# A change to a kernel

A Trainium2 kernel in raw Bass. Each change is traced through the code before it is run; then its result is given, and at the end why.

## The inputs

The reference program's inputs, by name, type and shape:

~~~text
x: float32 [16, 128, 256]
ctx_2048: float32 [16, 128, 256]
g_xattn: float32 [2]
g_ffn: float32 [2]
L0_xattn_Wq: float32 [256, 256]
L0_xattn_bq: float32 [256]
L0_xattn_Wkv: float32 [256, 512]
L0_xattn_bkv: float32 [512]
L0_xattn_Wp: float32 [256, 256]
L0_xattn_bp: float32 [256]
L0_ffn_w_norm: float32 [256]
L0_ffn_w_router: float32 [256, 32]
L0_ffn_w_gate: float32 [32, 256, 176]
L0_ffn_w_up: float32 [32, 256, 176]
L0_ffn_w_down: float32 [32, 176, 256]
L0_ffn_sw_gate: float32 [256, 704]
L0_ffn_sw_up: float32 [256, 704]
L0_ffn_sw_down: float32 [704, 256]
L0_ffn_w_shared_gate: float32 [256, 1]
L1_xattn_time_decay: float32 [256]
L1_xattn_time_first: float32 [256]
L1_ffn_gate_w: float32 [256, 8]
L1_ffn_w_gate: float32 [8, 256, 176]
L1_ffn_w_up: float32 [8, 256, 176]
L1_ffn_w_down: float32 [8, 176, 256]
L1_ffn_sw_gate: float32 [256, 352]
L1_ffn_sw_up: float32 [256, 352]
L1_ffn_sw_down: float32 [352, 256]
~~~

## The kernel

This version passes the check below. Parts that the changes do not touch are left out, as marked.

~~~python
from contextlib import ExitStack
import numpy as np
import concourse.bass as bass
from concourse import mybir
ALU = mybir.AluOpType
ACT = mybir.ActivationFunctionType
AX = mybir.AxisListType
F32 = mybir.dt.float32
BF16 = mybir.dt.bfloat16
F16 = mybir.dt.float16
U8 = mybir.dt.uint8
I8 = mybir.dt.int8
# ... lines 13 to 15 left out
P = 128
# ... lines 17 to 20 left out
def program(nc, a, out, stop=None):
    x, ctx_in = a["x"], a["ctx_2048"]
    B, T, C = x.shape
    NT = B
    NTOK = NT * T
    H = 16
    HD = C // H
    CK = C // P
# ... lines 29 to 32 left out
    FS0 = a["L0_ffn_sw_gate"].shape[1]
# ... lines 34 to 37 left out
    NG = NT // G
# ... lines 39 to 48 left out
    with ExitStack() as whole:
        def sem(name):
            return whole.enter_context(nc.semaphore(name))
        def buffers(stack):
            return lambda name, shape, dt=F32: stack.enter_context(nc.sbuf_tensor(name, shape, dt))
        sb = buffers(whole)
        bank = whole.enter_context(nc.psum_tensor("bank", [P, 8, 512], F32))
# ... lines 56 to 81 left out
        s_wf, s_wn, s_wr = sem("ffn0_weights_then_answers_loaded"), sem("ffn0_norm_then_answers_loaded"), sem("ffn0_router_then_answers_loaded")
        s_kept = sem("rows_kept")
        WID0 = [P] * (FS0 // P) + ([FS0 % P] if FS0 % P else [])
        NW0 = len(WID0)
# ... lines 86 to 88 left out
        late_sems = ("turned_outputs", "outputs_copied", "projections", "projections_added", "group_statistics", "deviations",
                     "rows_normalised", "offsets_ready", "turned_rows", "rows_copied", "router_products", "logits_copied", "exponents_ready",
                     "router_exponentials", "choices_marked", "places_counted", "places_taken", "destinations_ready", "residuals_ready",
                     "slots_numbered", "slots_marked", "table_products", "rows_chosen", "gate_products", "gates_passed", "up_products", "hidden_ready", "shared_answers", "shared_answers_added",
                     "vector_steps", "scale_logs", "groups_combined")
        sm_ = {n: sem("f0_" + n) for n in late_sems}
        mix_sems = ("pool_steps", "fades_spread", "starts_ready", "numbers_ready", "destinations_ready", "rows_copied", "keys_normalised",
                    "keys_turned", "mixed_ready", "mixed_turned", "rows_normalised", "rows_turned", "exponentials", "mixed_added",
                    "logits_copied", "router_products", "choices_marked", "places_taken", "places_counted", "places_copied", "counts_ready",
                    "logs", "first_statistics", "first_scales", "first_offsets", "second_statistics", "second_scales", "second_offsets",
# ... lines 99 to 101 left out
        s_td = sem("decay_weights_then_answers_loaded")
# ... lines 103 to 106 left out
        NW1 = len(WID1)
        xT = sb("xT", [P, CK, NTOK])
# ... lines 109 to 113 left out
        before, every = sb("before", [P, P], BF16), sb("every", [P, P], BF16)
# ... lines 115 to 122 left out
        with ExitStack() as attention:
# ... lines 124 to 158 left out
            def half(n):
                return slice(KB * (n % 2), KB * (n % 2) + KB)
# ... lines 161 to 165 left out
            group_index = {n: i for i, (n0, k) in enumerate(group_of) for n in range(n0, n0 + k)}
            tile_end = {last_reduction(NBLOCK * (H * (t + 1) + BEHIND + 1) + LEAD): t for t in range(NT)}
            keys_split_in, queries_split_in = ((0, 1), (1, 1), (1, 2), (0, 3)), ((0, 2), (1, 3), (0, 4), (1, 4))
            def fill_maxima(pe, block, count):
                for b in range(block, min(block + count, NBLK)):
# ... lines 171 to 182 left out
                    if k == 2 and b >= 12:
                        pe.wait_ge(s_q2[t % 2], 32 * (t // 2 + 1))
                        q, rows = query2[:, t % 2, h, :], slice(0, P)
# ... lines 186 to 240 left out
            def router(pe, g):
# ... lines 242 to 244 left out
                for k in range(G):
                    t = g * G + k
                    for c in range(CK):
                        mm = pe.matmul(bank[:, 2, k * (E0 + 1):(k + 1) * (E0 + 1)], xT[:, c, t * P:(t + 1) * P], wrt[:, c, :],
# ... lines 249 to 326 left out
            def offsets(ve, g):
                s = slice(g * G, (g + 1) * G)
# ... lines 329 to 334 left out
            def normalise(ve, g):
                s = slice(g * G, (g + 1) * G)
# ... lines 337 to 368 left out
            def attention_vector(ve):
# ... lines 370 to 379 left out
                ve.wait_ge(s_td, 32)
# ... lines 381 to 396 left out
            def deviations(ac, g):
                s = slice(g * G, (g + 1) * G)
# ... lines 399 to 415 left out
            def pad_queries(sp, t):
                for parity in range(2):
                    rows = slice(KB * parity, KB * parity + KB)
# ... lines 419 to 465 left out
            with ExitStack() as prepare:
                sp_ = buffers(prepare)
                ctx_sb = xT[:].rearrange("p c n -> p (c n)").rearrange("p (t c) -> p t c", c=C)
                vint = xT[:].rearrange("p c n -> p (c n)").bitcast(BF16)[:, 0:CK * NTOK].rearrange("p (c n) -> p c n", c=CK)
# ... lines 470 to 484 left out
                def counted(*events):
                    return {event: n + 1 for n, event in enumerate(events)}
# ... lines 487 to 516 left out
                def prepare_sync(sp):
# ... lines 518 to 537 left out
                    with nc.allow_non_contiguous_dma(reason="256 biases or weights, one per partition, and one column"):
# ... lines 539 to 543 left out
                        sp.dma_start(wnp[:], a["L0_ffn_w_norm"].rearrange("(c p) -> p c", p=P)).then_inc(s_wn, 16)
                        sp.dma_start(wrt[:, :, E0:E0 + 1], a["L0_ffn_w_shared_gate"].rearrange("(c p) n -> p c n", p=P)).then_inc(s_wr, 16)
                        sp.dma_start(decay[:], a["L1_xattn_time_decay"].rearrange("(c p) -> p c", p=P)).then_inc(s_td, 16)
                        sp.dma_start(u_first[:], a["L1_xattn_time_first"].rearrange("(c p) -> p c", p=P)).then_inc(s_td, 16)
                    sp.dma_start(wrt[:, :, 0:E0], a["L0_ffn_w_router"].rearrange("(c p) n -> p c n", p=P)).then_inc(s_wr, 16)
# ... lines 549 to 566 left out
                def prepare_tensor(pe):
# ... lines 568 to 613 left out
                    def read(event):
                        pe.wait_ge(s_prep_vector, vector_count[event])
                    def copied(event):
                        pe.wait_ge(s_prep_scalar, scalar_count[event])
# ... lines 618 to 671 left out
                def prepare_vector(ve):
# ... lines 673 to 681 left out
                    def inverses(g0, g1):
                        s = slice(g0 * G, g1 * G)
# ... lines 684 to 714 left out
                    def split_last():
                        buffer = split[keys_split_in[3][0]]
                        ve.wait_ge(s_prep_scalar, scalar_count["middle parts", 3])
                        for k in range(G):
                            n = slice(k * H, (k + 1) * H)
# ... lines 720 to 797 left out
                def prepare_scalar(ac):
# ... lines 799 to 809 left out
                    def root(g0, g1):
                        s = slice(g0 * G, g1 * G)
# ... lines 812 to 900 left out
                def prepare_pool(po):
# ... lines 902 to 906 left out
                    def quarter(g):
                        s = slice(g * G * H, (g + 1) * G * H)
# ... lines 909 to 954 left out
                        step(po.tensor_scalar(wp[:, c, :], wp[:, c, :], vscale[:, 0, c:c + 1], None, ALU.mult))
                    settle()
                prepare_sync(nc.sync)
                prepare_tensor(nc.tensor)
                prepare_vector(nc.vector)
                prepare_scalar(nc.scalar)
                prepare_pool(nc.gpsimd)
            weight8 = sa("weight8", [P, 4, NTOK], U8)
            turned8 = sa("turned8", [P, 3, NTOK // 256, P], U16)
            weight = sa("weight", [P, 3, NTOK // 256, P, 2], BF16)
            attention_tensor(nc.tensor)
            attention_vector(nc.vector)
            attention_scalar(nc.scalar)
            attention_sync(nc.sync)
            attention_pool(nc.gpsimd)
# ... lines 970 to 978 stand in the diff
            GU, DN = CK * 2 * F0, 2 * C
            more = late[:, 0:4, :].rearrange("p a n -> p (a n)")[:, 0:(SLOTS - OWN) * (GU + DN)].rearrange("p (s n) -> p s n", s=SLOTS - OWN)
            def gate_up(s):
                if s < OWN:
                    return wgu[:, s, :, :, :]
                return more[:, s - OWN, 0:GU].rearrange("p (c u n) -> p c u n", c=CK, u=2)
            def down(s):
                if s < OWN:
                    return wdn[:, s, :, :]
                return more[:, s - OWN, GU:].rearrange("p (c n) -> p c n", c=2)
            REST = F0 - P
            def rest_rows(e):
                return slice(KB * (e % 2), KB * (e % 2) + REST)
            s_ew = s_x + s_ctx + [s_wkv, s_wq, s_bv] + [sem(f"x0_weights_loaded_{s}") for s in range(2 * NG + 3, SLOTS)]
            def weights_loaded(s, n):
# ... lines 994 to 1004 left out
                s = e % SLOTS
                sp.dma_start(gate_up(s)[:, :, 0, :], a["L0_ffn_w_gate"][e].rearrange("(c p) n -> p c n", p=P)).then_inc(s_ew[s], 16)
                sp.dma_start(gate_up(s)[:, :, 1, :], a["L0_ffn_w_up"][e].rearrange("(c p) n -> p c n", p=P)).then_inc(s_ew[s], 16)
                first = REST * (e % 2)
                sp.dma_start(down(s)[:, 0, :], a["L0_ffn_w_down"][e][first:first + P, :]).then_inc(s_ew[s], 16)
                last = P - P * (e % 2)
                sp.dma_start(down(s)[rest_rows(e), 1, :], a["L0_ffn_w_down"][e][last:last + REST, :]).then_inc(s_ew[s], 16)
            def gate_bank(n):
                return 6 if n < NW0 and n % 2 else 0
            def up_bank(n):
                return 4 if n in range(2, NW0, 2) else 1
            def shared_gate_tensor(pe, i, g, c):
                n, w = i * NW0 + c, WID0[c]
                if n == 1:
# ... lines 1019 to 1026 stand in the diff
                if n == 2:
                    pe.wait_ge(sm_["rows_copied"], NG)
                elif n > 0:
                    pe.wait_ge(sm_["hidden_ready"], n - 1 if i == 0 and n > 1 else n)
                for k in range(CK):
                    mm = pe.matmul(bank[0:w, up_bank(n), :], swu[:, k, c * P:c * P + w], xT[:, k, g * 512:(g + 1) * 512], start=k == 0, stop=k == CK - 1)
                mm.then_inc(sm_["up_products"], 1)
            def shared_answers_tensor(pe, i, g, k0=0, k1=G):
                pe.wait_ge(sm_["hidden_ready"], NW0 * (i + 1))
                if i == 0:
                    pe.wait_ge(sm_["projections_added"], 2 * NG)
                for k in range(k0, k1):
                    n = i * G + k
# ... lines 1040 to 1062 stand in the diff
                    ve.wait_ge(sm_["shared_answers"], i * G + k + 1)
                    ve.wait_ge(sm_["residuals_ready"], g + 1)
                    ve.scalar_tensor_tensor(x_sb[:, t, :], bank[:, 6 + k % 2, 0:C], sgate[:, t:t + 1], x_sb[:, t, :],
                                            ALU.mult, ALU.add).then_inc(sm_["shared_answers_added"], 1)
            taken = {"n": 0}
            def carve(n):
                taken["n"] += n
                return spare[:, taken["n"] - n:taken["n"]]
            lg = carve(NT * (E0 + 1)).rearrange("p (g k e) -> p g k e", g=NG, k=G)
            ex = carve(NT * (E0 + K0 + 1)).rearrange("p (g k e) -> p g k e", g=NG, k=G)
            top8 = carve(NT * 8).rearrange("p (t k) -> p t k", k=8)
            idx8 = carve(NT * 8).bitcast(U32).rearrange("p (t k) -> p t k", k=8)
            hot = carve(2 * G * K0 * E0).rearrange("p (b t e) -> p b t e", b=2, e=E0)
            picked = carve(G * K0 * E0).rearrange("p (t e) -> p t e", e=E0)
            mask = carve(NT * E0 // 2).bitcast(BF16).rearrange("p (t e) -> p t e", e=E0)
            slots = carve(NT * K0 // 2).bitcast(BF16)
            total, share = carve(NT), carve(NT)
            table = buffers(first_experts)
            marked = [late[:, k, :].bitcast(BF16).rearrange("p (n s) -> p n s", s=P) for k in (6, 4)]
            numbered = [late[:, 7, k * G * K0 * E0:(k + 1) * G * K0 * E0].bitcast(BF16).rearrange("p (n a e) -> p n a e", a=2, e=E0) for k in range(2)]
            slot_b, slot_n, lane, lane_n = table("slot_b", [P, P], BF16), table("slot_n", [P, P], U32), table("lane", [P, 1]), table("lane_n", [P, 1], U32)
            tile_f, source = table("tile_f", [P, E0]), table("source", [P, E0], U32)
# ... lines 1085 to 1094 stand in the diff
                    sp.wait_ge(sm_["destinations_ready"], g // 2 + 1)
                    sp.dma_start(kept[P * (1 + g * G):P * (1 + (g + 1) * G), :].rearrange("(t p) c -> p t c", p=P),
                                 rows0[:, g * G:(g + 1) * G, :]).then_inc(s_kept, 16)
                sp.wait_ge(sm_["turned_outputs"], NG)
                for e in range(OWN, SLOTS):
                    load_expert(sp, e)
            def front_pool(po):
                po.wait_ge(s_ofree, NT)
                po.iota(slot_n[:], pattern=[[1, P]], base=0, channel_multiplier=0).then_inc(sm_["slots_numbered"], 1)
                po.iota(lane_n[:], pattern=[[1, 1]], base=0, channel_multiplier=1).then_inc(sm_["slots_numbered"], 1)
                po.wait_ge(sm_["slots_numbered"], 2)
                po.tensor_copy(slot_b[:], slot_n[:]).then_inc(sm_["slots_numbered"], 1)
                po.tensor_copy(lane[:], lane_n[:]).then_inc(sm_["slots_numbered"], 1)
                po.wait_ge(sm_["slots_numbered"], 4)
                for g in range(NG):
# ... lines 1110 to 1112 left out
                    for k in range(G):
                        n = slice(k * K0, (k + 1) * K0)
                        po.tensor_scalar(numbered[g % 2][:, n, 0, :], hot[:, g % 2, n, :], float(g * G + k + 1), None, ALU.mult).then_inc(sm_["slots_numbered"], 1)
                    po.tensor_scalar(numbered[g % 2][:, :, 1, :], hot[:, g % 2, :, :], lane[:, 0:1], None, ALU.mult).then_inc(sm_["slots_numbered"], 1)
            def front_tensor(pe):
# ... lines 1118 to 1137 left out
                def gate0(c):
                    shared_gate_tensor(pe, 0, 0, c)
                def up0(c):
                    shared_up_tensor(pe, 0, 0, c)
                def answers0(i):
                    shared_answers_tensor(pe, i, i)
                pe.wait_ge(s_ofree, NT)
                pe.wait_ge(sm_["outputs_copied"], 3)
                turn_outputs(pe, 3, 0)
                pe.wait_ge(s_wr, 32)
                pe.wait_ge(sm_["projections_added"], 5)
                router(pe, 0)
                project_half(pe, 3, 0, 6)
                project_half(pe, 3, 1, 7)
                turn_rows(pe, 1)
                pe.wait_ge(sm_["projections_added"], 6)
# ... lines 1154 to 1160 stand in the diff
                gate0(1)
                places(1)
                turn_rows(pe, 3)
                up0(1)
                router(pe, 3)
                gate0(2)
                places(2)
                up0(2)
                fill_table(0)
                gate0(3)
                up0(3)
                places(3)
                fill_table(1)
                gate0(4)
# ... lines 1175 to 1181 stand in the diff
            def front_scalar(ac):
                def copy_outputs(g):
                    ac.wait_ge(sm_["turned_outputs"], g + 1)
                    ac.copy(aT[:, g % 2, :, :].rearrange("p c n -> p (c n)"), flat(0, 2)).then_inc(sm_["outputs_copied"], 1)
                def copy_rows(g):
                    ac.wait_ge(sm_["turned_rows"], g + 1)
                    for c in range(CK):
                        m = ac.activation(xT[:, c, g * 512:(g + 1) * 512], bank[:, 4 + c, :], ACT.Copy, scale=wnp[:, c:c + 1])
                    m.then_inc(sm_["rows_copied"], 1)
                def copy_logits(g):
                    ac.wait_ge(sm_["router_products"], g + 1)
                    ac.copy(lg[:, g, :, :].rearrange("p k e -> p (k e)"), bank[:, 2, 0:G * (E0 + 1)]).then_inc(sm_["logits_copied"], 1)
                def normalise_rows(g):
                    ac.wait_ge(sm_["offsets_ready"], g)
                    for t in tiles(g):
# ... lines 1197 to 1207 left out
                ac.wait_ge(s_wn, 16)
# ... lines 1209 to 1242 left out
            def front_vector(ve):
# ... lines 1244 to 1247 left out
                def choose(g):
                    s = slice(g * G, (g + 1) * G)
# ... lines 1250 to 1273 left out
                def take_slots(g):
# ... lines 1275 to 1280 left out
                    with nc.allow_low_precision(reason="whole numbers, compared with those below 128"):
                        step(ve.tensor_reduce(slots[:, g * G * K0:(g + 1) * G * K0], picked[:], AX.X, ALU.add))
                def weigh(g0, g1):
                    s = slice(g0 * G, g1 * G)
# ... lines 1285 to 1310 left out
                def hidden0(i, c0, c1):
                    shared_hidden_vector(ve, i, c0, c1)
# ... lines 1313 to 1321 left out
                hidden0(0, 0, 1)
# ... lines 1323 to 1326 left out
                hidden0(0, 1, 2)
                take_slots(2)
                mark_slots(1)
                hidden0(0, 2, 3)
                take_slots(3)
                mark_slots(2)
                hidden0(0, 3, 4)
                weigh(0, 2)
                hidden0(0, 4, 5)
                mark_slots(3)
                hidden0(0, 5, 6)
# ... lines 1338 to 1345 left out
            with ExitStack() as experts:
# ... lines 1347 to 1375 left out
                def experts_tensor(pe):
# ... lines 1377 to 1394 left out
                    def turn_hidden(j):
# ... lines 1396 to 1398 left out
                        for k, first in enumerate((0, P, P + KB + REST)):
# ... lines 1400 to 1424 left out
                def experts_scalar(ac):
# ... lines 1426 to 1432 left out
                    def silu(e):
# ... lines 1434 to 1436 left out
                        ac.activation(esil[:, e % 2, :], bank[:, 2 + e % 2, 0:F0], ACT.Silu).then_inc(sx_["silu"], 1)
# ... lines 1438 to 1517 left out
            with ExitStack() as mixing:
                sm = buffers(mixing)
                w1d = sw[0:FC, 0:E1 * 2 * C].rearrange("p (e c n) -> p e c n", e=E1, c=2)
# ... lines 1521 to 1540 left out
                with ExitStack() as keys:
# ... lines 1542 to 1547 left out
                    hT_early = carve(NW1 * 512).rearrange("p (c n) -> p c n", c=NW1)
# ... lines 1549 to 1555 left out
                    def mixing_sync(sp):
# ... lines 1557 to 1567 left out
                        for c, w in enumerate(WID1):
# ... lines 1569 to 1596 left out
                        po.tensor_scalar(rows0[:, :, C + K1:C + 2 * K1], rows0[:, :, C + K1:C + 2 * K1], -FAR, None, ALU.add).then_inc(mx_["numbers_ready"], 1)
                        for g in range(NG):
                            dispatch(po, g)
                    def dispatch(po, g):
                        po.wait_ge(mx_["destinations_ready"], g + 1)
                        for t in tiles(g):
                            for k in range(K1):
                                po.indirect_dma_start(out=dispatched1, out_offset=bass.IndirectOffsetOnAxis(ap=put1[:, t, k:k + 1], axis=0),
                                                      in_=rows0[:, t, 0:ROW1], in_offset=None, bounds_check=ROWS1 - 1,
                                                      oob_is_err=False).then_inc(s_scatter1, 16)
                    def second_hidden_rows(g, c):
                        if g < 2:
                            return hT_early[:, c, :]
                        return hT[:, c + (NW1 if g == 2 else 0), :]
                    def second_gate_tensor(pe, g, c):
# ... lines 1612 to 1617 stand in the diff
                    def second_up_tensor(pe, g, c):
                        n, w = NG * NW0 + NW1 * g + c, WID1[c]
                        pe.wait_ge(sm_["hidden_ready"], n)
                        for k in range(CK):
                            mm = pe.matmul(bank[0:w, 1, :], v1u[:, k, c * P:c * P + w], xT[:, k, g * 512:(g + 1) * 512], start=k == 0, stop=k == CK - 1)
                        mm.then_inc(sm_["up_products"], 1)
                    def second_answers_tensor(pe, g, k, at):
                        pe.wait_ge(sm_["hidden_ready"], NG * NW0 + NW1 * (g + 1))
                        for c, w in enumerate(WID1):
                            mm = pe.matmul(at, second_hidden_rows(g, c)[0:w, k * P:(k + 1) * P], v1d[0:w, c, :], start=c == 0, stop=c == NW1 - 1)
                        mm.then_inc(sm_["shared_answers"], 1)
                    def second_answers_vector(ve, g, k, at):
                        t = g * G + k
                        ve.wait_ge(mx_["rows_normalised"], g + 1)
                        ve.wait_ge(sm_["shared_answers"], (NG + g) * G + k + 1)
                        ve.scalar_tensor_tensor(x_sb[:, t, :], at, tgates[:, 3:4], x_sb[:, t, :], ALU.mult, ALU.add).then_inc(sm_["shared_answers_added"], 1)
                    def mixing_tensor(pe):
# ... lines 1635 to 1664 left out
                        def router(g):
                            pe.wait_ge(mx_["rows_copied"], g + 1)
                            if g == 0:
                                pe.wait_ge(s_v1, 16 * (3 + NW1))
                            for k in range(G):
                                t = g * G + k
                                for c in range(CK):
                                    mm = pe.matmul(bank[:, 6, k * E1:(k + 1) * E1], xT[:, c, t * P:(t + 1) * P], w1r[:, c, :], start=c == 0, stop=c == CK - 1)
# ... lines 1673 to 1682 left out
                            pe.matmul(at, before[:], mask1[:, g * G:(g + 1) * G, :], start=False, stop=True).then_inc(mx_["places_counted"], 1)
                        def counts():
                            for t in range(NT):
                                mm = pe.matmul(bank[:, 2, 0:E1], every[:], mask1[:, t, :], start=t == 0, stop=t == NT - 1)
                            mm.then_inc(mx_["counts_ready"], 1)
                        pe.wait_ge(sx_["rows_scaled"], E0)
                        shared_gate_tensor(pe, 1, 1, 0)
                        shared_up_tensor(pe, 1, 1, 0)
                        shared_gate_tensor(pe, 1, 1, 1)
                        shared_up_tensor(pe, 1, 1, 1)
                        shared_gate_tensor(pe, 1, 1, 2)
                        shared_up_tensor(pe, 1, 1, 2)
                        shared_gate_tensor(pe, 1, 1, 3)
                        shared_up_tensor(pe, 1, 1, 3)
                        shared_gate_tensor(pe, 1, 1, 4)
# ... lines 1698 to 1707 stand in the diff
                        shared_answers_tensor(pe, 1, 1, 2, 3)
                        shared_answers_tensor(pe, 1, 1, 3, 4)
                        shared_gate_tensor(pe, 2, 2, 2)
                        shared_up_tensor(pe, 2, 2, 1)
                        shared_gate_tensor(pe, 2, 2, 3)
                        shared_up_tensor(pe, 2, 2, 2)
                        shared_gate_tensor(pe, 2, 2, 4)
                        turn_mixed(0)
                        shared_up_tensor(pe, 2, 2, 3)
# ... lines 1717 to 1726 stand in the diff
                        keys_taken(1)
                        turn_rows(0)
                        shared_answers_tensor(pe, 2, 2, 3, 4)
                        shared_up_tensor(pe, 3, 3, 0)
                        shared_gate_tensor(pe, 3, 3, 2)
                        shared_up_tensor(pe, 3, 3, 1)
                        shared_gate_tensor(pe, 3, 3, 3)
                        answers_taken(11)
                        router(0)
                        shared_up_tensor(pe, 3, 3, 2)
                        shared_gate_tensor(pe, 3, 3, 4)
                        shared_up_tensor(pe, 3, 3, 3)
                        rows_taken(0)
# ... lines 1740 to 1750 stand in the diff
                        shared_answers_tensor(pe, 3, 3, 1, 2)
                        shared_answers_tensor(pe, 3, 3, 2, 3)
                        second_gate_tensor(pe, 0, 1)
                        shared_answers_tensor(pe, 3, 3, 3, 4)
                        keys_taken(2)
                        turn_rows(1)
                        second_up_tensor(pe, 0, 0)
                        mixed_taken(1)
                        turn_mixed(2)
                        answers_taken(15)
                        router(1)
                        second_gate_tensor(pe, 0, 2)
                        second_up_tensor(pe, 0, 1)
                        rows_taken(1)
                        turn_keys(3)
# ... lines 1766 to 1822 left out
                    def mixing_scalar(ac):
# ... lines 1824 to 1827 left out
                        def scales(g, name):
                            s = slice(g * G, (g + 1) * G)
# ... lines 1830 to 1857 left out
                        def copy_rows(g):
                            ac.wait_ge(mx_["rows_turned"], g + 1)
                            ac.copy(xT[:, :, g * 512:(g + 1) * 512], flat(4, 6).rearrange("p (c n) -> p c n", c=CK)).then_inc(mx_["rows_copied"], 1)
                        def copy_logits(g):
                            ac.wait_ge(mx_["router_products"], g + 1)
                            ac.copy(lg1[:, g * G:(g + 1) * G, :].rearrange("p k e -> p (k e)"), bank[:, 6, 0:G * E1]).then_inc(mx_["logits_copied"], 1)
                        def copy_places(g):
                            ac.wait_ge(mx_["places_counted"], g + 1)
                            if g >= 2:
                                ac.wait_ge(mx_["places_taken"], g - 1)
                            ac.copy(at1[:, g % 2, :], bank[:, 6, 0:G * E1]).then_inc(mx_["places_copied"], 1)
                        def router_exponentials(g):
                            s = slice(g * G, (g + 1) * G)
                            ac.wait_ge(mx_["exponents_ready"], g + 1)
                            ac.activation(ex1[:, s, :], ex1[:, s, :], ACT.Exp).then_inc(mx_["router_exponentials"], 1)
# ... lines 1873 to 1879 stand in the diff
                        shared_scalar(ac, 1, 1, 2)
                        shared_scalar(ac, 1, 2, 3)
                        ac.wait_ge(s_got[0], 16 * G)
                        for c in range(CK):
                            m = ac.activation(fade[:, c, :], ctxT[:, c, 0:512], ACT.Identity, bias=decay[:, c:c + 1], scale=0.0)
                        m.then_inc(mx_["fades_spread"], 1)
                        shared_scalar(ac, 1, 3, 4)
                        shared_scalar(ac, 1, 4, 5)
                        shared_scalar(ac, 1, 5, 6)
                        shared_scalar(ac, 2, 0, 1)
                        ac.preload_act_table_set(LOGS)
                        scales(0, "first")
                        normalise(0, "first", "keys_normalised")
                        exponentials(0)
                        ac.preload_act_table_set(SILU)
# ... lines 1895 to 1984 left out
                    def mixing_vector(ve):
# ... lines 1986 to 2009 left out
                        def first_statistics(g):
                            ve.wait_ge(sm_["groups_combined"], g + 1)
                            ve.wait_ge(sm_["shared_answers_added"], (g + 1) * G)
                            statistics(g, "first")
                        def second_statistics(g):
                            ve.wait_ge(mx_["mixed_added"], g + 1)
                            statistics(g, "second")
                        def offsets(g, name):
                            s = slice(g * G, (g + 1) * G)
# ... lines 2019 to 2021 left out
                        def sum_keys(g):
                            v_before = ctxT[:, :, g * 512:(g + 1) * 512].rearrange("p c (s n) -> p c s n", n=T)[:, :, :, 0:T - 1]
                            ve.wait_ge(mx_["keys_raised"], g + 1)
                            if g > 0:
                                ve.wait_ge(mx_["denominators"], g)
                                settle()
                            ve.tensor_tensor_scan(wide(sumk[:]), wide(fade[:]), wide(ek[:]), 0.0, ALU.mult, ALU.add).then_inc(mx_["key_sums"], 1)
                            v_first = ctxT[:, :, g * 512:(g + 1) * 512].rearrange("p c (s n) -> p c s n", n=T)[:, :, :, 0]
                            ve.tensor_scalar(ekv[:].rearrange("p c (s n) -> p c s n", n=T)[:, :, :, 0], v_first, TINY, None, ALU.mult)
                            for c in range(CK):
                                m = ve.tensor_tensor(ekv[:, c, :].rearrange("p (s n) -> p s n", n=T)[:, :, 1:T], ek[:, c, :].rearrange("p (s n) -> p s n", n=T)[:, :, 1:T],
                                                     v_before[:, c, :, :], ALU.mult)
                            m.then_inc(mx_["keys_summed"], 1)
# ... lines 2035 to 2062 left out
                        def choose(g):
                            s = slice(g * G, (g + 1) * G)
# ... lines 2065 to 2085 left out
                        def place(g):
                            s, sk_ = slice(g * G, (g + 1) * G), slice(g * G * K1, (g + 1) * G * K1)
# ... lines 2088 to 2126 left out
                            settle()
                            step(ve.tensor_copy(owner_u[:], owner[:]))
                            step(ve.tensor_scalar(offset[:], offset[:], float(P), None, ALU.mult))
                            settle()
                            step(ve.scalar_tensor_tensor(row0f[:], owner[:], float(NTOK), offset[:], ALU.mult, ALU.add))
                            settle()
                            ve.tensor_scalar(row0_u[:], row0f[:], float(ROWS1 - P), None, ALU.min).then_inc(mx_["tables_ready"], 1)
                        def scatters_of_rows():
                            step(ve.tensor_tensor(turnsf[:], upto8[:, E1 - 1:E1].broadcast_to([P, YRING]), slots_n[:, 0:YRING], ALU.subtract))
                            settle()
                            step(ve.tensor_scalar(turnsf[:], turnsf[:], YRING / 2 - 0.5, 1.0 / YRING, ALU.add, ALU.mult))
                            settle()
                            step(ve.tensor_scalar(turnsf[:], turnsf[:], ROUND, -ROUND, ALU.add, ALU.add))
                            settle()
                            ve.tensor_scalar(turns_u[:], turnsf[:], 16.0, 16.0 * (E0 // YRING), ALU.mult, ALU.add).then_inc(mx_["tables_ready"], 1)
# ... lines 2142 to 2148 stand in the diff
                        def second_answers(g, k):
                            second_answers_vector(ve, g, k, bank[:, 6 + k % 2, 0:C])
                        def hidden0(i, c):
                            shared_hidden_vector(ve, i, c, c + 1)
                        def answers0(i, k):
                            shared_answers_vector(ve, i, i, k, k + 1)
                        hidden0(1, 0)
                        hidden0(1, 1)
                        hidden0(1, 2)
# ... lines 2158 to 2166 stand in the diff
                        answers0(1, 0)
                        sum_keys(0)
                        denominators(0)
                        answers0(1, 1)
                        numerators(0)
                        hidden0(2, 0)
                        answers0(1, 2)
                        answers0(1, 3)
                        hidden0(2, 1)
                        quotients(0)
                        hidden0(2, 2)
                        first_statistics(1)
# ... lines 2179 to 2187 stand in the diff
                        offsets(0, "second")
                        sum_keys(1)
                        denominators(1)
                        answers0(2, 1)
                        numerators(1)
                        hidden0(3, 0)
                        answers0(2, 2)
                        answers0(2, 3)
                        first_statistics(2)
                        hidden0(3, 1)
                        quotients(1)
                        offsets(2, "first")
                        hidden0(3, 2)
# ... lines 2201 to 2209 stand in the diff
                        answers0(3, 0)
                        numerators(2)
                        offsets(1, "second")
                        answers0(3, 1)
                        answers0(3, 2)
                        quotients(2)
                        answers0(3, 3)
                        first_statistics(3)
                        second_hidden(0, 0)
                        place(0)
                        offsets(3, "first")
                        add_mixed(2)
                        second_statistics(2)
                        second_hidden(0, 1)
                        choose(1)
                        second_hidden(0, 2)
                        sum_keys(3)
# ... lines 2227 to 2238 left out
                        second_statistics(3)
# ... lines 2240 to 2257 left out
                    mixing_sync(nc.sync)
                    mixing_pool(nc.gpsimd)
                    mixing_tensor(nc.tensor)
                    mixing_scalar(nc.scalar)
                    mixing_vector(nc.vector)
                with ExitStack() as experts1:
                    se = buffers(experts1)
                    erow1, erowT1 = se("erow1", [P, RING1, ROW1]), se("erowT1", [P, 2, CK, P])
                    esil1, eh1, ehT1 = se("esil1", [P, 2, F1]), se("eh1", [P, 2, F1]), se("ehT1", [FC, 2, 2, P])
                    yrow1 = se("yrow1", [P, YRING, C])
                    chosen1, summed1, target1 = se("chosen1", [P, 2, 2, K1]), se("summed1", [P, NB1, 2]), se("target1", [P, NB1], U32)
                    got_late = se("got_late", [P, 2 * G, K1 * C])
                    got_early = xT[:].rearrange("p c (t n) -> p (c t) n", n=K1 * C)
                    def got_half(i):
                        return (got_early if i < NG else got_late)[:, 2 * i % (2 * G):2 * i % (2 * G) + 2, :]
                    def half_fetched(i):
                        if i < NG:
                            return s_got[i], 16 * G + 16
                        event, loads = ((s_td, 2), (s_wf, 4), (s_wn, 1), (s_wr, 2))[i - NG]
                        return event, 16 * loads + 16
                    def last_answers(g, k):
                        return bank[:, ((g - (NG - 2)) * G + k) % 6, 0:C]
                    def experts1_sync(sp):
                        def fetch_rows(b):
                            if b >= RING1:
                                sp.wait_ge(sx_["rows_turned"], E0 + b - RING1 + 1)
                                sp.wait_ge(sx_["payload_read"], E0 + b - RING1 + 1)
                            r = sp.value_load(row0_u[0:1, b:b + 1], min_val=0, max_val=ROWS1 - P)
                            sp.dma_start(erow1[:, b % RING1, :], dispatched1[ds(r, P), :]).then_inc(s_er1[b % RING1], 16)
                        sp.wait_ge(mx_["tables_ready"], 1)
                        sp.wait_ge(mx_["mixed_ready"], NG)
                        sp.wait_ge(mx_["mixed_turned"], NG)
                        sp.wait_ge(s_scatter1, 16 * NT * K1)
                        for b in range(NB1):
                            fetch_rows(b)
                        sp.wait_ge(sm_["hidden_ready"], NG * (NW0 + NW1))
                        sp.wait_ge(mx_["tables_ready"], 2)
# ... lines 2295 to 2308 left out
                    def experts1_tensor(pe):
# ... lines 2310 to 2344 left out
                        pe.wait_ge(sm_["hidden_ready"], NG * (NW0 + NW1))
# ... lines 2346 to 2366 left out
                    def experts1_scalar(ac):
# ... lines 2368 to 2372 left out
                        def silu(b):
# ... lines 2374 to 2376 left out
                            ac.activation(esil1[:, b % 2, :], bank[:, 2 + b % 2, 0:F1], ACT.Silu).then_inc(sx_["silu"], 1)
# ... lines 2378 to 2392 left out
                    def experts1_vector(ve):
# ... lines 2394 to 2423 left out
                        def half_of(i):
                            return slice(2 * i, 2 * i + 2), got_half(i)
# ... lines 2426 to 2470 left out
~~~

## The check

Each version is built for the chip and then run in the instruction-level simulator with its race detector on. The run must end, and the outputs must be finite and agree with the reference within bounds. A version can fail by a data race, a semaphore race, a deadlock, NaN or inf, wrong values, a read of memory that it has not written, or a refusal by the build. The simulator fills memory that was never written with NaN and refuses most reads of bytes that still belong to an earlier tile.

## Change 1, to the kernel above

~~~diff
--- before.py
+++ after.py
@@ -970,9 +970,13 @@
         with ExitStack() as ffn:
             sf = buffers(ffn)
             sw = sf("sw", [P, 2 * CK * FS0 + NW0 * C])
-            swg = sw[:, 0:CK * FS0].rearrange("p (c n) -> p c n", c=CK)
-            swu = sw[:, CK * FS0:2 * CK * FS0].rearrange("p (c n) -> p c n", c=CK)
+            LAST, HALF = NW0 - 1, slice(FS0 % P, 2 * (FS0 % P))
+            WHOLE = LAST * P
+            swg = sw[:, 0:CK * WHOLE].rearrange("p (c n) -> p c n", c=CK)
+            swu = sw[:, CK * WHOLE:2 * CK * WHOLE].rearrange("p (c n) -> p c n", c=CK)
+            swb = sw[:, 2 * CK * WHOLE:2 * CK * FS0].rearrange("p (c n) -> p c n", c=CK)
             swd = sw[:, 2 * CK * FS0:].rearrange("p (c n) -> p c n", c=NW0)
+            rows_of = [slice(0, w) for w in WID0[:LAST]] + [HALF]
             hT, sil = sf("hT", [P, NW0, 512]), sf("sil", [P, 2, 512])
             first_experts = ffn.enter_context(ExitStack())
             wgu, wdn = buffers(first_experts)("wgu", [P, OWN, CK, 2, F0]), buffers(first_experts)("wdn", [P, OWN, 2, C])
@@ -1019,8 +1023,11 @@
                     pe.wait_ge(sm_["projections_added"], 2 * NG - 1)
                 elif n > 0:
                     pe.wait_ge(sm_["gates_passed"], n - 1 if i == 0 else n)
+                if c == 0 and i > 1:
+                    pe.wait_ge(sm_["hidden_ready"], n - 1)
                 for k in range(CK):
-                    mm = pe.matmul(bank[0:w, gate_bank(n), :], swg[:, k, c * P:c * P + w], xT[:, k, g * 512:(g + 1) * 512], start=k == 0, stop=k == CK - 1)
+                    weights = swb[:, k, :] if c == LAST else swg[:, k, c * P:c * P + w]
+                    mm = pe.matmul(bank[0:P, gate_bank(n), :], weights, xT[:, k, g * 512:(g + 1) * 512], start=k == 0, stop=k == CK - 1)
                 mm.then_inc(sm_["gate_products"], 1)
             def shared_up_tensor(pe, i, g, c):
                 n, w = i * NW0 + c, WID0[c]
@@ -1040,23 +1047,25 @@
                     if n >= 2:
                         pe.wait_ge(sm_["shared_answers_added"], n - 1)
                     for c, w in enumerate(WID0):
-                        mm = pe.matmul(bank[:, 6 + k % 2, 0:C], hT[0:w, c, k * P:(k + 1) * P], swd[0:w, c, :], start=c == 0, stop=c == NW0 - 1)
+                        mm = pe.matmul(bank[:, 6 + k % 2, 0:C], hT[rows_of[c], c, k * P:(k + 1) * P], swd[rows_of[c], c, :], start=c == 0, stop=c == NW0 - 1)
                     mm.then_inc(sm_["shared_answers"], 1)
             def shared_scalar(ac, i, c0, c1):
                 for c in range(c0, c1):
                     n, w = i * NW0 + c, WID0[c]
                     ac.wait_ge(sm_["gate_products"], n + 1)
                     if n >= 2:
-                        ac.wait_ge(sm_["hidden_ready"], n - 1)
-                    ac.activation(sil[0:w, n % 2, :], bank[0:w, gate_bank(n), :], ACT.Silu).then_inc(sm_["gates_passed"], 1)
+                        ac.wait_ge(sm_["hidden_ready"], n if c == 0 else n - 1)
+                    ac.activation(sil[rows_of[c], n % 2, :], bank[0:w, gate_bank(n), :], ACT.Silu).then_inc(sm_["gates_passed"], 1)
             def shared_hidden_vector(ve, i, c0, c1):
                 for c in range(c0, c1):
                     n, w = i * NW0 + c, WID0[c]
                     ve.wait_ge(sm_["gates_passed"], n + 1)
-                    ve.wait_ge(sm_["up_products"], n + 1)
+                    if c < LAST:
+                        ve.wait_ge(sm_["up_products"], i * LAST + c + 1)
                     if i > 0 and c == 0:
                         ve.wait_ge(sm_["shared_answers"], G * i)
-                    ve.tensor_tensor(hT[0:w, c, :], sil[0:w, n % 2, :], bank[0:w, up_bank(n), :], ALU.mult).then_inc(sm_["hidden_ready"], 1)
+                    r = rows_of[c]
+                    ve.tensor_tensor(hT[r, c, :], sil[r, n % 2, :], bank[r, up_bank(n) if c < LAST else gate_bank(n), :], ALU.mult).then_inc(sm_["hidden_ready"], 1)
             def shared_answers_vector(ve, i, g, k0=0, k1=G):
                 for k in range(k0, k1):
                     t = g * G + k
@@ -1085,10 +1094,12 @@
             def front_sync(sp):
                 full = FS0 // P * P
                 sp.wait_ge(s_ofree, NT)
-                sp.dma_start(swg, a["L0_ffn_sw_gate"].rearrange("(c p) n -> p c n", p=P)).then_inc(s_wf, 16)
-                sp.dma_start(swu, a["L0_ffn_sw_up"].rearrange("(c p) n -> p c n", p=P)).then_inc(s_wf, 16)
+                for n, (columns, whole) in enumerate((("L0_ffn_sw_gate", swg), ("L0_ffn_sw_up", swu))):
+                    columns = a[columns].rearrange("(c p) n -> p c n", p=P)
+                    sp.dma_start(whole, columns[:, :, 0:WHOLE]).then_inc(s_wf, 16)
+                    sp.dma_start(swb[:, :, n * (P // 2):(n + 1) * (P // 2)], columns[:, :, WHOLE:]).then_inc(s_wf, 16)
                 sp.dma_start(swd[:, 0:FS0 // P, :], a["L0_ffn_sw_down"][0:full, :].rearrange("(c p) n -> p c n", p=P)).then_inc(s_wf, 16)
-                sp.dma_start(swd[0:FS0 - full, FS0 // P, :], a["L0_ffn_sw_down"][full:, :]).then_inc(s_wf, 16)
+                sp.dma_start(swd[HALF, FS0 // P, :], a["L0_ffn_sw_down"][full:, :]).then_inc(s_wf, 16)
                 for e in range(OWN):
                     load_expert(sp, e)
                 for g in range(NG):
@@ -1154,7 +1165,7 @@
                 places(0)
                 router(pe, 1)
                 turn_rows(pe, 2)
-                pe.wait_ge(s_wf, 64)
+                pe.wait_ge(s_wf, 96)
                 gate0(0)
                 up0(0)
                 router(pe, 2)
@@ -1175,7 +1186,6 @@
                 up0(4)
                 gate0(5)
                 fill_table(2)
-                up0(5)
                 fill_table(3)
                 pe.wait_ge(sm_["rows_chosen"], 1)
                 answers0(0)
@@ -1612,6 +1622,8 @@
                         n, w = NG * NW0 + NW1 * g + c, WID1[c]
                         pe.wait_ge(mx_["rows_copied"], g + 1)
                         pe.wait_ge(sm_["gates_passed"], n)
+                        if g == 0 and c == 0:
+                            pe.wait_ge(sm_["hidden_ready"], n - 1)
                         for k in range(CK):
                             mm = pe.matmul(bank[0:w, 0, :], v1g[:, k, c * P:c * P + w], xT[:, k, g * 512:(g + 1) * 512], start=k == 0, stop=k == CK - 1)
                         mm.then_inc(sm_["gate_products"], 1)
@@ -1698,10 +1710,9 @@
                         shared_gate_tensor(pe, 1, 1, 5)
                         shared_up_tensor(pe, 1, 1, 4)
                         shared_gate_tensor(pe, 2, 2, 0)
-                        shared_up_tensor(pe, 1, 1, 5)
-                        shared_gate_tensor(pe, 2, 2, 1)
                         pe.wait_ge(sx_["answers_weighted"], E0)
                         shared_answers_tensor(pe, 1, 1, 0, 1)
+                        shared_gate_tensor(pe, 2, 2, 1)
                         turn_keys(0)
                         shared_answers_tensor(pe, 1, 1, 1, 2)
                         shared_up_tensor(pe, 2, 2, 0)
@@ -1717,10 +1728,9 @@
                         shared_gate_tensor(pe, 2, 2, 5)
                         shared_up_tensor(pe, 2, 2, 4)
                         shared_gate_tensor(pe, 3, 3, 0)
-                        shared_up_tensor(pe, 2, 2, 5)
-                        shared_gate_tensor(pe, 3, 3, 1)
                         keys_taken(0)
                         turn_keys(1)
+                        shared_gate_tensor(pe, 3, 3, 1)
                         shared_answers_tensor(pe, 2, 2, 0, 1)
                         shared_answers_tensor(pe, 2, 2, 1, 2)
                         shared_answers_tensor(pe, 2, 2, 2, 3)
@@ -1740,11 +1750,10 @@
                         turn_keys(2)
                         mixed_taken(0)
                         turn_mixed(1)
+                        shared_gate_tensor(pe, 3, 3, 5)
                         shared_up_tensor(pe, 3, 3, 4)
-                        shared_gate_tensor(pe, 3, 3, 5)
                         logits_taken(0)
                         places(0)
-                        shared_up_tensor(pe, 3, 3, 5)
                         second_gate_tensor(pe, 0, 0)
                         places_taken(0)
                         shared_answers_tensor(pe, 3, 3, 0, 1)
@@ -1873,7 +1882,7 @@
                         def silu1(g, c):
                             n, w = NG * NW0 + NW1 * g + c, WID1[c]
                             ac.wait_ge(sm_["gate_products"], n + 1)
-                            ac.wait_ge(sm_["hidden_ready"], n - 1)
+                            ac.wait_ge(sm_["hidden_ready"], n if g == 0 and c == 0 else n - 1)
                             ac.activation(sil[0:w, n % 2, :], bank[0:w, 0, :], ACT.Silu).then_inc(sm_["gates_passed"], 1)
                         ac.wait_ge(mx_["decay_steps"], 2)
                         shared_scalar(ac, 1, 0, 1)
@@ -2142,7 +2151,7 @@
                         def second_hidden(g, c):
                             n, w = NG * NW0 + NW1 * g + c, WID1[c]
                             ve.wait_ge(sm_["gates_passed"], n + 1)
-                            ve.wait_ge(sm_["up_products"], n + 1)
+                            ve.wait_ge(sm_["up_products"], NG * LAST + NW1 * g + c + 1)
                             if c == 0 and g > 0:
                                 ve.wait_ge(sm_["shared_answers"], G * (NG + 1 if g == 1 else NG))
                             ve.tensor_tensor(second_hidden_rows(g, c)[0:w, :], sil[0:w, n % 2, :], bank[0:w, 1, :], ALU.mult).then_inc(sm_["hidden_ready"], 1)
@@ -2158,9 +2167,9 @@
                         combine(0, 4)
                         hidden0(1, 3)
                         combine(1, 4)
+                        hidden0(1, 5)
+                        first_statistics(0)
                         hidden0(1, 4)
-                        first_statistics(0)
-                        hidden0(1, 5)
                         offsets(0, "first")
                         combine(2, 4)
                         ve.wait_ge(sm_["groups_combined"], 2)
@@ -2179,9 +2188,9 @@
                         hidden0(2, 3)
                         add_mixed(0)
                         offsets(1, "first")
+                        hidden0(2, 5)
+                        second_statistics(0)
                         hidden0(2, 4)
-                        second_statistics(0)
-                        hidden0(2, 5)
                         combine(3, 8)
                         ve.wait_ge(sm_["groups_combined"], 3)
                         answers0(2, 0)
@@ -2201,9 +2210,9 @@
                         choose(0)
                         hidden0(3, 3)
                         add_mixed(1)
+                        hidden0(3, 5)
+                        sum_keys(2)
                         hidden0(3, 4)
-                        sum_keys(2)
-                        hidden0(3, 5)
                         second_statistics(1)
                         denominators(2)
                         ve.wait_ge(sm_["groups_combined"], 4)
~~~

### Trace

**Step 1. Hunks in order.**
- 970: `sw` keeps its size; `swg`, `swu` shrink to `WHOLE` columns, `swb` takes the remainder, `rows_of` and `HALF` are new.
- 1019: the gate matmul writes `bank[0:P, ...]`, with `swb` for `c == LAST`; new `hidden_ready` wait for `c == 0 and i > 1`.
- 1040: answers, Silu and hidden product use `rows_of[c]`; the `up_products` count becomes `i * LAST + c + 1`; Silu's `hidden_ready` wait grows for `c == 0`.
- 1085: six loads on `s_wf` instead of four; the last `swd` rows go to partitions `HALF`.
- 1154: `pe.wait_ge(s_wf, 96)`.
- 1175, 1698, 1717, 1740: the up products of chunk 5 vanish; gates 1 of groups 2 and 3 and gate 5 of group 3 move.
- 1612, 1873, 2142: second FFN waits adjusted.
- 2158, 2179, 2201: hidden product 5 now precedes 4.

**Step 2. Layout of `sw`.**
Gates 0 to 5 give `NW0 = 6`, `LAST = 5`, `WHOLE = 640`. The line setting FS0's value is not printed, but `P // 2` in the loads fits `FS0 % P = 64`, so FS0 = 704 and `HALF = slice(64, 128)`. `swb` has 2·CK·64 columns, that is CK rows of 128. Loads n=0 and n=1 fill columns 0:64 and 64:128, each from `columns[:, :, WHOLE:]`, 64 wide. Shapes agree, and every byte read is loaded.

**Step 3. Operands of chunk 5.**
The matmul yields gate on PSUM rows 0:64 and up on 64:128. ACT reads rows 0:64 and writes `sil[64:128]`. The vector product takes one SBUF and one PSUM input, both starting at 64, and writes `hT[64:128]`. One PSUM input respects the limit in the Trainium skill's "PSUM — Partial Sum Buffer". The answers matmul then uses `hT` and `swd` on partitions 64:128, a legal row position; the `swd` load targets `HALF`. The operands match.

**Step 4. Can gate bank 0 be overwritten before the up half is read?**
Group 0 chunk 5 sits in bank 6 (`n < NW0 and n % 2`). Its next writer there, the group's answers, waits `hidden_ready >= 6`.
For group 1, chunk 5 (n=11) is in bank 0. Hidden order is 0,1,2,3,5,4, so product 5 raises `hidden_ready` to 11. `gate(2,0)`, n=12, waits `gates_passed >= 12` and `hidden_ready >= 11`. Group 3: product 5 raises the count to 23, and `second_gate(0,0)`, n=24, waits 23. Both readers are done in each case, and ACT precedes VectorE through `gates_passed`.

**Step 5. Sil slots with the swapped order.**
Chunk 4 (n=10, slot 0) is now consumed at count 12. Silu of n=12 waits `n if c == 0`, 12. Silu of n=11, slot 1, waits 10, which covers n=9. Silu of n=13 waits 12, which covers n=11, consumed at 11. For the second FFN, n=24 waits 24. No slot is reused early.

**Step 6. Up counts.**
Each group gives five increments. Hidden(1,4) waits 5+4+1 = 10; the first second-FFN product waits 20+1 = 21, and exactly 20 come before. `up(1,4)`, n=10, waits `hidden_ready >= 10`, products 0 to 3. `up(2,0)`, n=12, waits 12. Bank 1 is safe.

**Step 7. Does a reorder close a cycle?**
Hidden(1,5) needs Silu n=11, which needs gate(1,5), issued before `up(1,4)`. `first_statistics(0)` then needs earlier combined rows and answers. Silu n=12 waits 12, given by hidden(1,4), which precedes `offsets(0, "first")`; `scales` follows Silu n=12. No loop appears. Gate(2,1) needs Silu n=12 only. For group 3, gate(3,5) was moved ahead of `up(3,4)`, matching hidden(3,5) ahead of hidden(3,4). `sum_keys(2)` now stands before hidden(3,4) and needs `keys_raised`; `turn_keys(2)` is already issued before gate(3,5). Parts of the scalar order are left out, so that chain cannot be read in full; nothing printed shows a cycle.

**Step 8. Who else counts on `s_wf`?**
The semaphore is named `ffn0_weights_then_answers_loaded`, so it serves twice. The front now raises it six times: two per matrix in the loop, then two for `swd`, total 96. `pe.wait_ge(s_wf, 96)` agrees. The second use is in `half_fetched`:
`event, loads = ((s_td, 2), (s_wf, 4), (s_wn, 1), (s_wr, 2))[i - NG]`
`return event, 16 * loads + 16`.
The neighbouring entries confirm the meaning of `loads`: `s_td` has two loads, `s_wn` one, `s_wr` two. Entry `s_wf` still says 4, and no hunk touches it.
Could a clear between the two uses make the number right? With four loads the base was 64 and the threshold 80, exactly 64 + 16, so the scheme relies on no clear. None is printed.

**Step 9. Following the stale threshold.**
For i = NG+1 the answer load should bring the semaphore from 96 to 112. The wait for 80 is already met by the front loads, long before the answer rows are fetched. `got_half(i)` is `got_late[:, 2 * i % (2 * G):...]`, filled by that load and read by a consumer in the last part. The exact fetch and add lines are left out, but `half_fetched` exists to give their event and count. The Trainium skill's "DMA: Bandwidth & Descriptors" says landed data is known only from the full completion increment; here the wait expresses nothing about this load. Halves on other semaphores do not help here.
So the read of `got_late` and the DMA write into it have nothing ordering them. Stale or NaN bytes may follow, but the unordered pair exists on every schedule.

**Step 10. Weighing.**
The PSUM and slot handling closes on counts 11, 12, 17, 23 and 24. The stale `(s_wf, 4)` does not close: its wait of 80 lies below the new base of 96. A race detector should meet the unordered write and read of `got_late`. Less likely labels for the same fault are a semaphore race or a read of the unfilled half. The forecast is a data race in the final answer fetch.

Verdict before the run: it fails with a data race (chance of passing: 5 in 100).

### Result

The version failed with a data race.

~~~text
RaceCondition: Single-core race (core 0)
READ(got_late) without proper synchronization with prior op WRITE(got_late) that updates ffn0_weights_then_answers_loaded to 112, but this READ only waited on ffn0_weights_then_answers_loaded >= 96. The prior op is SDMA packets on HWDGE queue of SP (qSPDynamicHW) engines 0,1,2,3,4,5,6,7,8,9,10,11,12,13,14,15 (#617 on engine 0).
Prior Instruction I-18791 :  SP DMACopy out=[dt.float32@got_late_set+1024:[[4096, 128], [512, 2], [1, 512]]] in=[dt.float32@answered_rows_1_set+655360:[[512, 128], [65536, 2], [1, 512]]] queue=qSPDynamicHW mode=Copy oob_is_err=True cce_op=AluOpType.bypass single_packet=False ant_dge_precooked=True  update:S[ffn0_weights_then_answers_loaded]+=16
Current Instruction I-21650 : DVE TensorTensor wait:S[ffn0_weights_then_answers_loaded]>=80 out=[dt.float32@x_sb_set+2560:[[4096, 128], [1, 512]]] in=[dt.float32@x_sb_set+2560:[[4096, 128], [1, 512]], dt.float32@got_late_set+1024:[[4096, 128], [512, 2], [1, 256]]] op=AluOpType.add  update:S[x0_first_choices_added]++1
~~~

## Trying a fix

Step 9 found this fault. The DVE read, I-21650, waits for ffn0_weights_then_answers_loaded >= 80, which is 16 * 4 + 16 from the entry (s_wf, 4); the SP write of got_late, I-18791, raises it to 112. Six front loads make 96, so the entry must say 6.

~~~diff
--- before.py
+++ after.py
@@ -2283,5 +2283,5 @@
                         if i < NG:
                             return s_got[i], 16 * G + 16
-                        event, loads = ((s_td, 2), (s_wf, 4), (s_wn, 1), (s_wr, 2))[i - NG]
+                        event, loads = ((s_td, 2), (s_wf, 6), (s_wn, 1), (s_wr, 2))[i - NG]
                         return event, 16 * loads + 16
                     def last_answers(g, k):
~~~

With six loads half_fetched returns 16 * 6 + 16 = 112, the count that the message gives for the write, so the reader waits for the whole answer load. The count is reachable, so no deadlock comes from it. The other three entries keep their loads. The remaining risk is a second fault behind the first, in left-out lines or in the new order of chunk 5; the bank and slot counts in the trace close, and the run got as far as the last additions. Chance of passing: 90 in 100.

The patched version passed the check.

The run confirms the entry 6 and shows no second fault; the patched version was not run on a chip. The patch cures the fault: the vector add now waits for the answer load that fills its half. It gives up no part of the change, and the only order it adds is the missing one. The constant stands at one printed place; the other three entries rightly stay as they were.

## Why change 1 failed

The rule comes from `return event, 16 * loads + 16`: `loads` must equal the number of earlier loads on that semaphore. Before the change, four loads gave 64, and the wait for 64 + 16 could be met only by the answer load. A chip would be harmed too: the DMA page says data has landed only at the full increment, and the short wait says nothing of the answer load, so the add may read stale rows (not run).

The trace in hindsight. The forecast was right, by the real cause; steps 8 and 9 decided it. One remark in step 2 is false: the line that sets FS0, `FS0 = a["L0_ffn_sw_gate"].shape[1]`, is printed. Nothing in the verdict rests on that remark.

Step 2 inferred FS0 = 704 from `P // 2`. Step 4 named the group's answers as the next writer of bank 6 although the banks of `fill_table` are left out. Step 7 left the scalar order partly open, and step 9 did not see the fetch and add lines; the message supplies that pair. The pass of the patched version settles, for the simulator only, the doubts about `swb`, bank reuse and the reordered products.

To carry over. When a change alters the number of loads on a semaphore that a later phase goes on counting, recount every threshold built on the old number of loads, including those in tables far from the edited lines.
